# A change to a kernel

A Trainium2 kernel in Tile for eight cores. Each change is traced through the code before it is run; then its result is given, and at the end why.

## The inputs

From the reference program:

~~~python
kernel_name = 'mk_xattn_ffn_d2_seqx_r4_5add20'
~~~

The reference program's inputs, by name, type and shape, before any split over the cores:

~~~text
x: bfloat16 [4, 512, 256]
ctx_1024: bfloat16 [4, 512, 256]
L0_xattn_W_diff: bfloat16 [256, 256]
L0_xattn_b_diff: bfloat16 [256]
L0_xattn_ln_g: bfloat16 [256]
L0_xattn_ln_b: bfloat16 [256]
L0_xattn_W1: bfloat16 [1024, 256]
L0_xattn_b1: bfloat16 [1024]
L0_xattn_W2: bfloat16 [256, 1024]
L0_xattn_b2: bfloat16 [256]
L0_ffn_W_in: bfloat16 [256, 256]
L0_ffn_b_in: bfloat16 [256]
L0_ffn_W_gate: bfloat16 [256, 8]
L0_ffn_b_gate: bfloat16 [8]
L0_ffn_W1: bfloat16 [8, 256, 1024]
L0_ffn_b1: bfloat16 [8, 1024]
L0_ffn_W2: bfloat16 [8, 1024, 256]
L0_ffn_b2: bfloat16 [8, 256]
L0_ffn_W_out: bfloat16 [256, 256]
L0_ffn_b_out: bfloat16 [256]
L1_xattn_Wq: bfloat16 [256, 256]
L1_xattn_bq: bfloat16 [256]
L1_xattn_Wk: bfloat16 [256, 256]
L1_xattn_bk: bfloat16 [256]
L1_xattn_Wv: bfloat16 [256, 256]
L1_xattn_bv: bfloat16 [256]
L1_xattn_Wo: bfloat16 [256, 256]
L1_xattn_bo: bfloat16 [256]
L1_ffn_w_red: bfloat16 [256, 16]
L1_ffn_wg: bfloat16 [8, 16]
L1_ffn_W1: bfloat16 [8, 256, 512]
L1_ffn_b1: bfloat16 [8, 512]
L1_ffn_W2: bfloat16 [8, 512, 256]
L1_ffn_b2: bfloat16 [8, 256]
~~~

## The kernel

This version passes the check below. Parts that the changes do not touch are left out, as marked.

~~~python
import contextlib
import concourse.bass as bass
import concourse.tile as tile
from concourse import mybir
from concourse.masks import make_identity
ACT = mybir.ActivationFunctionType
OP = mybir.AluOpType
AX = mybir.AxisListType
F32 = mybir.dt.float32
F16 = mybir.dt.float16
BF = mybir.dt.bfloat16
P = 128
S_LIM = 75.0
def input_shard_spec():
    b = (("core_a", "core_b"), None, None)
    return {"x": b, "ctx_1024": b}
def kernel(tc, ins, outs):
    nc = tc.nc
    with (
        tc.tile_pool(name="wt", bufs=1) as wt,
        tc.tile_pool(name="act", bufs=1) as sb,
        tc.tile_pool(name="work", bufs=2) as wk,
        tc.tile_pool(name="big", bufs=4) as big,
        tc.tile_pool(name="tp", bufs=2, space=bass.MemoryType.PSUM) as tpp,
    ):
        body(nc, tc, ins, outs, wt, sb, wk, big, tpp)
def body(nc, tc, ins, outs, wt, sb, wk, big, tpp):
    pe, dve, act, pool, sp = nc.tensor, nc.vector, nc.scalar, nc.gpsimd, nc.sync
    pools = contextlib.ExitStack()
    psp = pools.enter_context(tc.tile_pool(name="ps", bufs=2, space=bass.MemoryType.PSUM))
    ppp = pools.enter_context(tc.tile_pool(name="pp", bufs=2, space=bass.MemoryType.PSUM))
    pss = pools.enter_context(tc.tile_pool(name="pss", bufs=1, space=bass.MemoryType.PSUM))
    def pp_():
        return ppp.tile([P, 512], F32, tag="pp", name="pp")
    def ps():
        return psp.tile([P, 512], F32, tag="ps", name="ps")
    def tp(dt=F16):
        return tpp.tile([P, 1024], dt, tag="tp", name="tp")
    order = contextlib.ExitStack()
    order.enter_context(tc.manual_schedule())
    half = wt.tile([P, 1], F32, name="half")
    pool.memset(half[:], 0.5)
    mhalf = wt.tile([P, 8], F32, name="mhalf")
    pool.memset(mhalf[:], -0.5)
    idf = wt.tile([P, P], F32, name="idf")
    make_identity(nc, idf[:])
    wqp = wt.tile([P, 2, 16, 32], BF, name="wqp")
    wkp = wt.tile([P, 2, 16, 32], BF, name="wkp")
    bqp = wt.tile([1, 16, 32], BF, name="bqp")
    bkp = wt.tile([1, 16, 32], BF, name="bkp")
# ... lines 51 to 53 left out
    ones = wt.tile([1, 512], F16, name="ones")
# ... lines 55 to 59 left out
    xt = sb.tile([P, 4, 256], BF, name="xt")
    ct = sb.tile([P, 4, 256], BF, name="ct")
# ... lines 62 to 64 left out
    warm = wt.tile([P, 1], F32, name="warm")
    act.activation(out=warm[:], in_=half[:], func=ACT.Tanh)
    def load_w(name, k, n, eng=sp, tag=None):
        t = wt.tile([P, k, n], BF, tag=tag or "w_" + name, name="w_" + name)
        eng.dma_start(out=t[:], in_=ins[name].rearrange("(k p) n -> p k n", p=P))
        return t
    def load_wT(name, k, n, src=None, dst=None):
        t = dst if dst is not None else wt.tile([P, k, n], BF, tag="wT_" + name, name="wT_" + name)[:]
        sp.dma_start_transpose(out=t, in_=ins[name][:, :] if src is None else src)
        return t
    row = {}
    def load_row(n, eng):
        t = wt.tile([1, 256], BF, name="row_" + n)
        eng.dma_start(out=t[:], in_=ins[n].rearrange("(o n) -> o n", o=1))
        row[n] = t[:]
    col_off = {}
    def load_cols(t, n, cnt, r, eng):
        src = ins[n]
        if len(src.shape) == 2:
            src = src.rearrange("e h -> (e h)")
        eng.dma_start(out=t[r:r + cnt, :], in_=src.rearrange("(k p) -> k p", p=P))
        col_off[n] = r
    def load_small(n, shape, src, eng=sp):
        t = wt.tile(shape, BF, name="s_" + n)
        eng.dma_start(out=t[:], in_=src)
        return t
    wdT = load_wT("L0_xattn_W_diff", 2, 256)
    ctT = sb.tile([P, 2, 512], BF, name="ctT")
# ... lines 93 to 97 left out
    bc = sb.tile([P, 3, 256], BF, name="bc")
# ... lines 99 to 101 left out
    rowsA = wt.tile([16, 128], BF, name="rowsA")
# ... lines 103 to 116 left out
    rowsB = wt.tile([96, 128], BF, name="rowsB")
# ... lines 118 to 120 left out
    for e in range(8):
        a = wt.tile([P, 2, 1024], BF, tag=f"mw1_{e}", name=f"mw1_{e}")
        sp.dma_start(out=a[:], in_=ins["L0_ffn_W1"][e].rearrange("(k p) n -> p k n", p=P))
        b = wt.tile([P, 8, 256], BF, tag=f"mw2_{e}", name=f"mw2_{e}")
# ... lines 125 to 136 left out
    id16 = wt.tile([P, P], F16, name="id16")
    dve.tensor_copy(out=id16[:], in_=idf[:])
    idb = wt.tile([P, P], BF, name="idb")
    dve.tensor_copy(out=idb[:], in_=idf[:])
    def rsqrt(out, in_, n):
        pool.tensor_tensor(out=out, in0=in_, in1=mhalf[0:in_.shape[0], 0:n], op=OP.pow)
    def ln_stats(src, n, tag, make=None):
        st = wk.tile([P, n, 6], F32, tag="st" + tag, name="st")
        mv = wk.tile([P, n, 2], F32, tag="mv" + tag, name="mv")
        ve = wk.tile([P, n], F32, tag="ve" + tag, name="ve")
        rs = wk.tile([P, n], F32, tag="rs" + tag, name="rs")
        def aggr(i):
            dve.bn_aggr(out=mv[:, i, :], in_=st[:, i, :])
            dve.tensor_scalar(out=ve[:, i:i + 1], in0=mv[:, i, 1:2], scalar1=1e-5, scalar2=None, op0=OP.add)
            rsqrt(rs[:, i:i + 1], ve[:, i:i + 1], 1)
# ... lines 152 to 158 left out
    LCLIP = -18.420680743952367
    CL = 256e-8
    TT = sb.tile([P, 2, 4, 256], F32, tag="T1", name="TT")
    TK, TQ = TT[:, 0], TT[:, 1]
    LL = sb.tile([P, 2, 4, 256], F16, tag="L8", name="LL")
    LK, LQ = LL[:, 0], LL[:, 1]
    sums = wk.tile([P, 8], F32, name="sums")
    S = wk.tile([P, 8], F32, name="S")
    lnS = wk.tile([P, 8], F32, name="lnS")
    lim = wk.tile([P, 8], F32, name="lim")
    shf = wk.tile([P, 4], F32, name="shf")
    rinv = wk.tile([P, 8], F32, name="rinv")
    ab = wk.tile([P, 2, 8], F32, name="ab")
    nmr = wk.tile([P, 4], F32, name="nmr")
    lr = sb.tile([P, 4, 256], F16, tag="lr", name="lr")
    diff = sb.tile([P, 2, 256], F16, name="diff")
    st = wk.tile([P, 4, 6], F32, name="st4")
    mv = wk.tile([P, 4, 2], F32, name="mv4")
    ve = wk.tile([P, 4], F32, name="ve4")
    rs = wk.tile([P, 4], F32, name="rs4")
    qown = sb.tile([P, 2, 256], F32, tag="ra", name="qown")
    base = sb.tile([P, 2, 256], F32, tag="rb", name="base")
    xb = sb.tile([P, 2, 256], F32, name="xb")
# ... lines 182 to 211 left out
    blk = wt.tile([P, P], BF, name="blk")
    pool.memset(blk[:], 0.0)
    hsel = wt.tile([P, 64], BF, name="hsel")
# ... lines 215 to 218 left out
    bq16 = wt.tile([1, 512], BF, name="bq16")
    pool.tensor_scalar(out=bq16[:], in0=bqpf, scalar1=0.0625, scalar2=None, op0=OP.mult)
    vA = sb.tile([P, 4, 16, 17], F16, name="vA")
    pool.memset(vA[:], 1.0)
    slot = wt.tile([P, 2, P], F16, name="slot")
    pool.iota(slot[:], pattern=[[P, 2], [1, P]], base=-512, channel_multiplier=0, allow_small_or_imprecise_dtypes=True)
    upper = wt.tile([P, P], F16, name="upper")
    pool.memset(upper[:], 1.0)
    pool.affine_select(out=upper[:], in_=upper[:], compare_op=OP.is_gt, fill=0.0, base=0, pattern=[[1, P]], channel_multiplier=-1)
    bq4 = wt.tile([4, 4, 32], BF, name="bq4")
    pool.memset(bq4[:], 0.0)
    sp.dma_start(out=bq4[:, :, 0:16], in_=ins["L1_xattn_bq"].rearrange("(g h d) -> g h d", h=4, d=16))
    blk4 = wt.tile([4, 512], F16, name="blk4")
# ... lines 232 to 234 left out
    allone = wt.tile([P, P], F16, name="allone")
    pool.memset(allone[:], 1.0)
    ecst = wt.tile([P, 16], F32, name="ecst")
    pool.memset(ecst[:], 2.718281828459045)
    vW = sb.tile([P, 4, 256], F16, name="vW")
# ... lines 240 to 243 left out
    kT = sb.tile([P, 4, 512], F16, name="kT")
    def kT_mm(g):
        p = ps()
        for d in range(2):
            pe.matmul(out=p[:], lhsT=wkpf[:, d, g * P:(g + 1) * P], rhs=ctT[:, d, :], start=(d == 0), stop=(d == 1))
        return p
# ... lines 250 to 257 left out
    for i in range(2):
        kp = wk.tile([P, 256], F32, name="kp")
        qp = wk.tile([P, 256], F32, name="qp")
# ... lines 261 to 268 left out
    diffT = sb.tile([P, 2, 256], F16, name="diffT")
# ... lines 270 to 272 left out
    lrT = sb.tile([P, 2, 512], F16, tag="lrT", name="lrT")
    psc = pss.tile([P, 2, 2, 256], F32, tag="pss", name="psc")
    mn = wk.tile([P, 3, 2], F32, name="mn")
    SC = 1.0 / (16.0 * 256.0)
# ... lines 277 to 303 left out
    wc0 = wt.tile([P, 2, 16], F16, name="wc0")
# ... lines 305 to 307 left out
    e0 = sb.tile([P, 2, 512], F16, tag="lr", name="e0")
    rsum = wk.tile([P, 2], F32, name="rsum")
    nri = wk.tile([P, 2], F32, name="nri")
    eT = sb.tile([P, 4, 256], F16, tag="lrT", name="eT")
    f = sb.tile([P, 2, 256], F32, tag="rc", name="f")
# ... lines 313 to 318 left out
    cols = {"A": wt.tile([P, 14], F32, name="colsA"), "B": wt.tile([P, 96], F32, name="colsB")}
# ... lines 320 to 331 left out
    pbk = tpp.tile([P, 512], F32, tag="tp", name="pbk")
# ... lines 333 to 337 left out
    bkc = wt.tile([P, 4], F32, name="bkc")
    act.copy(out=bkc[:], in_=pbk[:, 0:4])
    def kT_ev(g, p):
        act.activation(out=kT[:, g, :], in_=p[:], func=ACT.Identity, bias=bkc[:, g:g + 1])
    kT_ev(0, pk0)
    kT_ev(1, pk1)
    hn = sb.tile([P, 2, 256], F16, name="hn")
    hT = sb.tile([P, 2, 256], F16, name="hT")
    def make_f(i):
        dve.scalar_tensor_tensor(out=f[:, i, :], in0=pvs[i][:, 0:256], scalar=nri[:, i:i + 1], in1=base[:, i, :], op0=OP.mult, op1=OP.add)
# ... lines 348 to 352 left out
    def col(n, j):
        o = col_off[n] + j
        return cols["B" if n in ("L0_ffn_b1", "L1_ffn_b1") else "A"][:, o:o + 1]
    def transpose_tok(src16, evac):
        t = tp()
        for i in range(2):
            for d in range(2):
                pe.transpose(out=t[:, d * 256 + i * P:d * 256 + (i + 1) * P], in_=src16[:, i, d * P:(d + 1) * P], identity=id16[:])
        evac(t)
    def transpose_halves(src16, evacs):
        for d in range(2):
            t = tp()
            for i in range(2):
                pe.transpose(out=t[:, i * P:(i + 1) * P], in_=src16[:, i, d * P:(d + 1) * P], identity=id16[:])
            evacs[d](t[:, 0:256])
    def normed(src, mv, rs, out):
        for i in range(2):
            dve.tensor_scalar(out=out[:, i, :], in0=src[:, i, :], scalar1=mv[:, i, 0:1], scalar2=rs[:, i:i + 1], op0=OP.subtract, op1=OP.mult)
    normed(f, mv, rs, hn)
    binb = wt.tile([P, 2], BF, name="binb")
# ... lines 373 to 380 left out
    bg = wt.tile([1, 8], F32, name="bg")
    dve.tensor_tensor(out=bg[:], in0=p[0:1, 0:8], in1=bgate[:], op=OP.add)
    bgr = wt.tile([1, 16], F16, name="bgr")
    dve.tensor_copy(out=bgr[:, 0:8], in_=bg[:])
    dve.tensor_tensor(out=bgr[:, 8:16], in0=bg[:], in1=bgr[:, 0:8], op=OP.subtract)
    mid = sb.tile([P, 8, 256], F16, tag="T1", name="mid")
    po2 = pss.tile([P, 2, 512], F32, tag="pss", name="po2")
    for i in range(2):
        pe.matmul(out=po2[:, i, 0:256], lhsT=ones[:, 0:P], rhs=row["L0_xattn_b2"], start=True, stop=False)
    def mlp_w2(k2):
        for k in (2 * k2, 2 * k2 + 1):
            for i in range(2):
                pe.matmul(out=po2[:, i, 0:256], lhsT=mid[:, k, i * P:(i + 1) * P], rhs=wx2T[:, k, :], start=False, stop=(k == 7))
# ... lines 394 to 407 left out
    o = sb.tile([P, 2, 256], F32, tag="ra", name="o")
    def make_o(i):
        dve.tensor_tensor(out=o[:, i, :], in0=po2[:, i, 0:256], in1=f[:, i, :], op=OP.add)
    mv, rs = ln_stats(o, 2, "o", make_o)
    qq = wt.tile([P, 4, P], BF, name="qq")
    qf = sb.tile([P, 4, P], F32, tag="lr", name="qf")
# ... lines 414 to 431 left out
    kz = wk.tile([P, 4, 512], BF, name="kz", bufs=1)
    for g in range(4):
        if g % 2 == 0:
            kf = sb.tile([P, 2, 512], BF, tag=("lr", "lrT")[g // 2], name="kf")
# ... lines 436 to 439 left out
    x1 = sb.tile([P, 2, 256], F32, tag="rb", name="x1")
    for i in range(2):
        dve.scalar_tensor_tensor(out=o[:, i, :], in0=o[:, i, :], scalar=mv[:, i, 0:1], in1=bc[:, 1, :], op0=OP.subtract, op1=OP.mult)
    def make_x1(i, rs=rs):
        dve.scalar_tensor_tensor(out=x1[:, i, :], in0=o[:, i, :], scalar=rs[:, i:i + 1], in1=xb[:, i, :], op0=OP.mult, op1=OP.add)
    def logits(hiT, loT, wc, bias, lg):
        p = ps()
        for i in range(2):
            pi = p[:, i * 16:(i + 1) * 16]
            if bias is not None:
                pe.matmul(out=pi, lhsT=ones[:, 0:P], rhs=bias[:], start=True, stop=False)
            for d in range(2):
                pe.matmul(out=pi, lhsT=hiT[:, d, i * P:(i + 1) * P], rhs=wc[:, d, :], start=(bias is None and d == 0), stop=False)
            for d in range(2):
                pe.matmul(out=pi, lhsT=loT[:, d, i * P:(i + 1) * P], rhs=wc[:, d, :], start=False, stop=(d == 1))
        dve.tensor_reduce(out=lg[:], in_=p[:, 0:32].rearrange("p (i a e) -> p i e a", i=2, a=2), axis=AX.X, op=OP.add)
# ... lines 456 to 458 left out
    hi = wk.tile([P, 2, 256], F16, tag="xhi", bufs=1, name="xhi")
    lo = wk.tile([P, 2, 256], F16, tag="xlo", bufs=1, name="xlo")
    xc = wk.tile([P, 2, 256], F32, tag="xn", bufs=1, name="xc")
    for i in range(2):
        dve.tensor_scalar(out=hi[:, i, :], in0=x1[:, i, :], scalar1=mv[:, i, 0:1], scalar2=rs[:, i:i + 1], op0=OP.subtract, op1=OP.mult)
    hiT = sb.tile([P, 2, 256], F16, name="hiT")
    loT = sb.tile([P, 2, 256], F16, name="loT")
# ... lines 466 to 469 left out
    tT = sb.tile([P, 2, 256], F16, name="tT")
# ... lines 471 to 481 left out
    psp = pools.enter_context(tc.tile_pool(name="ps1", bufs=4, space=bass.MemoryType.PSUM, reuse_waits="tile"))
    accp = pools.enter_context(tc.tile_pool(name="accp", bufs=1, space=bass.MemoryType.PSUM))
    md0 = sb.tile([P, 8, 256], F16, tag="T1", name="md0")
# ... lines 485 to 497 left out
    lg = wk.tile([P, 2, 8], F32, tag="lg", name="lg")
    mx8 = wk.tile([P, 2, 8], F32, name="mx8")
    route = sb.tile([P, 2, 8], F32, name="route")
    ex = wk.tile([P, 2, 8], F32, name="ex")
    den = wk.tile([P, 2], F32, name="den")
    lgm = wk.tile([P, 2, 8], F32, name="lgm")
    msk = wk.tile([P, 2, 8], F16, name="msk")
    posx = sb.tile([P, 2, 8], F32, name="posx")
    t16 = sb.tile([P, 2, 256], F16, name="t16")
# ... lines 507 to 531 left out
    def ring(shape, name, bufs, part):
        return wk.tile(shape, F16, tag=name + "2" * part, bufs=1 if part else bufs, name=name)
    def onehot(e, part=0):
        oh = ring([P, 2, P], "oh", 4, part)
        for i in range(2):
            dve.tensor_scalar(out=oh[:, i, :], in0=slot[:, part, :], scalar1=posx[:, i, e:e + 1], scalar2=None, op0=OP.is_equal)
        ohs[e] = oh
    def weigh(e, part=0):
        ohw = ring([P, 2, P], "ohw", 4, part)
        pool.tensor_tensor(out=ohw[:], in0=ohs[e][:] if e else id16[:].unsqueeze(1).to_broadcast([P, 2, P]), in1=route[:, :, e:e + 1].to_broadcast([P, 2, P]), op=OP.mult)
        ohws[e] = ohw
    def gather_x(e, part=0):
        p = ps()
        for d in range(2):
            for i in range(2):
                pe.matmul(out=p[:, d * P:(d + 1) * P], lhsT=t16[:, i, d * P:(d + 1) * P], rhs=ohs[e][:, i, :], start=(i == 0), stop=(i == 1))
        xe = ring([P, 2, P], "xe", 3, part)
        act.copy(out=xe[:].rearrange("p a b -> p (a b)"), in_=p[:, 0:256])
        xes[e] = xe
    def first(e, part=0):
        md = sb.tile([P, 8, P], F16, tag="L8", name="md") if part else big.tile([P, 8, P], F16, tag="big", name="md")
# ... lines 553 to 566 left out
    def second(e, part=0):
        p = ps()
        for k in range(8):
            pe.matmul(out=p[:, 0:256], lhsT=mdl[e][:, k, :], rhs=mw2[e][:, k, :], start=(k == 0), stop=(k == 7))
        y = ring([P, 256], "y", 3, part)
        act.copy(out=y[:], in_=p[:, 0:256])
        ys[e] = y
    def turn(e, part=0):
        if not part:
            sel[e] = ring([P, 256], "sel", 4, 0)
            sp.dma_start_transpose(out=sel[e][:].rearrange("p (i n) -> p i n", i=2), in_=ohws[e][:].rearrange("p i n -> p (i n)"))
            return
        t = tp()
        for i in range(2):
            pe.transpose(out=t[:, i * P:(i + 1) * P], in_=ohws[e][:, i, :], identity=id16[:])
        s = ring([P, 256], "sel", 3, part)
        dve.tensor_copy(out=s[:], in_=t[:, 0:256])
        sel[e] = s
    accP = [accp.tile([P, 512], F32, tag=f"accP{d}", name=f"accP{d}") for d in range(2)]
    def scatter(e, last=False):
        for d in range(2):
            pe.matmul(out=accP[d][:, 0:256], lhsT=ys[e][:, d * P:(d + 1) * P], rhs=sel[e][:], start=False, stop=last)
    onehot(1)
    onehot(2)
    y0 = wk.tile([P, 2, 256], F16, name="y0", bufs=1)
    def dense_w2(i):
        p = ps()
        for k in range(8):
            pe.matmul(out=p[:, 0:256], lhsT=md0[:, k, i * P:(i + 1) * P], rhs=mw2[0][:, k, :], start=(k == 0), stop=(k == 7))
        act.copy(out=y0[:, i, :], in_=p[:, 0:256])
# ... lines 597 to 602 left out
    r16 = wk.tile([P, 2, 8], F16, tag="r16", name="r16")
# ... lines 604 to 607 left out
    cnt = wt.tile([1, 16], F32, name="cnt")
# ... lines 609 to 613 left out
    cnt8 = wt.tile([1, 8], F32, name="cnt8")
    dve.tensor_tensor(out=cnt8[:], in0=cnt[:, 0:8], in1=cnt[:, 8:16], op=OP.add)
    cmax = wt.tile([1, 1], F32, name="cmax")
    dve.reduce_max(out=cmax[:], in_=cnt8[:, 1:8], axis=AX.X)
    fits = wt.tile([1, 1], mybir.dt.int32, name="fits")
    dve.tensor_scalar(out=fits[:], in0=cmax[:], scalar1=128.5, scalar2=None, op0=OP.is_lt)
    rT = sb.tile([8, 256], F16, name="rT")
# ... lines 621 to 634 left out
    for e in range(1, 8):
# ... lines 636 to 660 left out
        if e == 2:
            wgf = wt.tile([8, 16], F32, name="wgf")
            wgs = wt.tile([8, 16], F32, name="wgs")
            wss = wt.tile([8, 1], F32, name="wss")
            wrs = wt.tile([8, 1], F32, name="wrs")
# ... lines 666 to 670 left out
        if e == 3:
            p = ps()
            pe.transpose(out=p[0:16, 0:8], in_=wgf[:], identity=idf[0:8, 0:8])
            wgT = wt.tile([16, 8], F32, name="wgT")
# ... lines 675 to 678 left out
            wredT = wt.tile([16, 2, P], F32, name="wredT")
            dve.tensor_copy(out=wredT[:].rearrange("p a b -> p (a b)"), in_=t[0:16, 0:256])
        if e == 4:
# ... lines 682 to 684 left out
            wc1 = wt.tile([P, 2, 16], F16, name="wc1")
# ... lines 686 to 688 left out
        if e == 5:
            n2 = wt.tile([16, 1], F32, name="n2")
# ... lines 691 to 694 left out
        if e == 6:
            n2m = wt.tile([1, 1], F32, name="n2m")
# ... lines 697 to 699 left out
            safe = wt.tile([1, 1], mybir.dt.int32, name="safe")
# ... lines 701 to 703 left out
        if e in (2, 3, 4, 5):
            j = e - 2
            if j < 2:
                kz_ = wt.tile([P, 4, 512], F16, tag=("wT_L0_xattn_W1", "wT_L0_xattn_W2")[j], name="kTz")[:]
            else:
                if j == 2:
                    kz23 = sb.tile([P, 2, 4, 512], F16, tag="T1", name="kTz")
# ... lines 711 to 719 left out
    accT = sb.tile([P, 2, 2, P], F16, name="accT")
# ... lines 721 to 724 left out
    for e in range(8):
        a = wt.tile([P, 2048], BF, tag=f"mw1_{e}", name=f"nw_{e}")
# ... lines 727 to 733 left out
    psp = pools.enter_context(tc.tile_pool(name="psb", bufs=2, space=bass.MemoryType.PSUM, reuse_waits="tile"))
    wide = [contextlib.ExitStack() for _ in range(2)]
    ps2 = [wide[s].enter_context(tc.tile_pool(name=f"ps2{s}", bufs=1, side=("right", "left")[s], space=bass.MemoryType.PSUM, reuse_waits="tile")) for s in range(2)]
    turns = [0, 0]
    def tpf():
        return tpp.tile([P, 512], F32, tag="tp", name="tpf")
    def ps_pair():
        turns[0] += 1
        return ps2[(turns[0] - 1) % 2].tile([P, 2, 4, P], F32, tag="ps2", name="ps2")
    x2 = sb.tile([P, 2, 256], F32, tag="rc", name="x2")
    xa = sb.tile([P, 2, 256], F16, name="xa")
    xaT = sb.tile([P, 2, 2, P], F16, name="xaT")
    qT = sb.tile([P, 2, 4, P], F16, name="qT")
    stt = sb.tile([P, 2, 4, 6], F32, name="stt")
    mvv = sb.tile([P, 2, 4, 2], F32, name="mvv")
    vee = sb.tile([P, 2, 4], F32, name="vee")
    rss = sb.tile([P, 2, 4], F32, name="rss")
    def stats1(src, i, s):
        dve.bn_stats(out=stt[:, i, s, :], in_=src)
        dve.bn_aggr(out=mvv[:, i, s, :], in_=stt[:, i, s, :])
        dve.tensor_scalar(out=vee[:, i, s:s + 1], in0=mvv[:, i, s, 1:2], scalar1=1e-5, scalar2=None, op0=OP.add)
        rsqrt(rss[:, i, s:s + 1], vee[:, i, s:s + 1], 1)
        return mvv[:, i, s, 0:1], rss[:, i, s:s + 1]
    def tr1(src, dst):
        t = tp()
        for d in range(2):
            pe.transpose(out=t[:, d * P:(d + 1) * P], in_=src[:, d * P:(d + 1) * P], identity=id16[:])
        dve.tensor_copy(out=dst.rearrange("p d n -> p (d n)"), in_=t[:, 0:256])
    def fold_max(i):
        with tc.If(is_safe == 0, preferred_fallthrough_block=False):
            nm = sb.tile([P, 16, 32], F16, tag="nm", name="nm")
            pool.memset(nm[:], 0.0)
            mx = sb.tile([P, 16], F32, tag="mx", name="mx")
            p = ps()
            for h in range(16):
                g, j = h // 4, h % 4
                pe.matmul(out=p[:], lhsT=qT[32 * j:32 * j + 32, i, g, :], rhs=kT[32 * j:32 * j + 32, g, :], start=True, stop=True)
                dve.reduce_max(out=mx[:, h:h + 1], in_=p[:], axis=AX.X)
            dve.tensor_scalar(out=nm[:, :, 16], in0=mx[:], scalar1=-1.0, scalar2=None, op0=OP.mult)
            t = tp()
            for g in range(4):
                pe.transpose(out=t[:, g * P:(g + 1) * P], in_=nm[:, g * 4:g * 4 + 4, :].rearrange("p h d -> p (h d)"), identity=id16[:])
            dve.tensor_tensor(out=qT[:, i].rearrange("p g n -> p (g n)"), in0=qT[:, i].rearrange("p g n -> p (g n)"), in1=t[:, 0:512], op=OP.add)
    def scores(i, u):
        g, j0 = u // 2, (u % 2) * 2
        p = ps_pair()
        for k in range(4):
            for jj in range(2):
                j = j0 + jj
                pe.matmul(out=p[:, jj, k, :], lhsT=kTz[j][:, g, k * P:(k + 1) * P], rhs=qT[:, i, g, :], start=True, stop=True)
        pt = big.tile([P, 2, 4, P], BF, tag="big", name="pt")
        act.activation(out=pt[:].rearrange("p j k n -> p (j k n)"), in_=p[:].rearrange("p j k n -> p (j k n)"), func=ACT.Exp, scale=0.25)
        return pt
    def pv(i, u, pt, po):
        for jj in range(2):
            h = (u // 2) * 4 + (u % 2) * 2 + jj
            for k in range(4):
                pe.matmul(out=po[:, h * 17:(h + 1) * 17], lhsT=pt[:, jj, k, :], rhs=vA[:, k, h, :], start=(k == 0), stop=(k == 3))
    rden = sb.tile([P, 2, 16], F32, name="rden")
    cx16 = sb.tile([P, 2, 256], F16, name="cx16")
    cxT = sb.tile([P, 2, 2, P], F16, name="cxT")
    x3 = sb.tile([P, 2, 256], F32, name="x3")
    hi1 = sb.tile([P, 2, 256], F16, name="hi1")
    lo1 = sb.tile([P, 2, 256], F16, name="lo1")
    xc1 = sb.tile([P, 2, 256], F32, tag="rb", name="xc1")
    hT1 = sb.tile([P, 2, 2, P], F16, name="hT1")
    lT1 = sb.tile([P, 2, 2, P], F16, name="lT1")
    lg1 = sb.tile([P, 2, 8], F32, name="lg1")
    gate = sb.tile([P, 2, 8], F32, name="gate")
    gT = sb.tile([8, 2, P], F16, name="gT")
    sm1 = sb.tile([P, 2, 40], F32, name="sm1")
    g16 = sb.tile([P, 2, 8], F16, name="g16")
    acc1 = sb.tile([P, 2, 256], F32, tag="ra", name="acc1")
    def post_chain(i, po):
        pov = po[:, 0:272].rearrange("p (h d) -> p h d", d=17)
        dve.reciprocal(out=rden[:, i, :], in_=pov[:, :, 16])
        dve.tensor_tensor(out=cx16[:, i, :].rearrange("p (h d) -> p h d", d=16), in0=pov[:, :, 0:16], in1=rden[:, i, :].unsqueeze(2).to_broadcast([P, 16, 16]), op=OP.mult)
        yield 0.9
        tr1(cx16[:, i, :], cxT[:, i])
        yield 0.8
        p = tpf()
        pe.matmul(out=p[:, 0:256], lhsT=ones[:, 0:P], rhs=row["L1_xattn_bo"], start=True, stop=False)
        for d in range(2):
            pe.matmul(out=p[:, 0:256], lhsT=cxT[:, i, d, :], rhs=wo_[:, d, :], start=False, stop=(d == 1))
        dve.tensor_tensor(out=x3[:, i, :], in0=p[:, 0:256], in1=x2[:, i, :], op=OP.add)
        m, r = stats1(x3[:, i, :], i, 1)
        dve.tensor_scalar(out=xc1[:, i, :], in0=x3[:, i, :], scalar1=m, scalar2=None, op0=OP.subtract)
        dve.tensor_scalar(out=hi1[:, i, :], in0=x3[:, i, :], scalar1=m, scalar2=r, op0=OP.subtract, op1=OP.mult)
        yield 2.8
        tr1(hi1[:, i, :], hT1[:, i])
        dve.scalar_tensor_tensor(out=lo1[:, i, :], in0=xc1[:, i, :], scalar=r, in1=hi1[:, i, :], op0=OP.mult, op1=OP.subtract)
        yield 0.9
        tr1(lo1[:, i, :], lT1[:, i])
        yield 0.8
        p = tpf()
        n = 0
        for src in (hT1, lT1):
            for d in range(2):
                pe.matmul(out=p[:, 0:16], lhsT=src[:, i, d, :], rhs=wc1[:, d, :], start=(n == 0), stop=(n == 3))
                n += 1
        dve.tensor_reduce(out=lg1[:, i, :], in_=p[:, 0:16].rearrange("p (a e) -> p e a", a=2), axis=AX.X, op=OP.add)
        mx, lm, ex1, sm = sm1[:, i, 0:8], sm1[:, i, 8:16], sm1[:, i, 16:24], sm1[:, i, 24:25]
        dve.reduce_max(out=mx[:, 0:1], in_=lg1[:, i, :], axis=AX.X)
        dve.tensor_scalar(out=lm, in0=lg1[:, i, :], scalar1=mx[:, 0:1], scalar2=None, op0=OP.subtract)
        pool.tensor_tensor(out=ex1, in0=ecst[:, 0:8], in1=lm, op=OP.pow)
        yield 2.5
        dve.reduce_sum(out=sm, in_=ex1, axis=AX.X)
        dve.reciprocal(out=sm, in_=sm)
        dve.tensor_scalar(out=gate[:, i, :], in0=lm, scalar1=0.0, scalar2=sm, op0=OP.is_ge, op1=OP.mult)
        dve.tensor_copy(out=g16[:, i, :], in_=gate[:, i, :])
    gbc = sb.tile([P, 2, P], F16, name="gbc")
    mdw = sb.tile([P, 2, 4, P], F16, tag="lrT", name="mdw")
    def weigh_last(ee):
        dve.tensor_tensor(out=mdw[:, ee], in0=md[7][:, ee], in1=gbc[:, ee:ee + 1, :].to_broadcast([P, 4, P]), op=OP.mult)
    def b2_t(i):
        t = tp()
        pe.transpose(out=t[0:8, 0:P], in_=g16[:, i, :], identity=id16[:])
        if i == 1:
            for ee in range(2):
                pe.transpose(out=t[:, (1 + ee) * P:(2 + ee) * P], in_=g16[:, 1, 6 + ee:7 + ee].to_broadcast([P, P]), identity=id16[:])
        dve.tensor_copy(out=gT[:, i, :], in_=t[0:8, 0:P])
        if i == 1:
            dve.tensor_copy(out=gbc[:].rearrange("p e n -> p (e n)"), in_=t[:, P:3 * P])
    def b2_mm(i):
        p = tpf()
        pe.matmul(out=p[:, 0:256], lhsT=gT[:, i, :], rhs=nb2[:], start=True, stop=True)
        dve.tensor_tensor(out=acc1[:, i, :], in0=p[:, 0:256], in1=acc1[:, i, :], op=OP.add)
    mine = [sb.tile([P, 256], BF, name=f"mine{i}") for i in range(2)]
    def moe1_w1(i, pr, tick):
        p = [w1p[1 - pr % 2].tile([P, 4, P], F32, tag="w1p", name="w1p") for _ in range(2)]
        md = big.tile([P, 2, 4, P], F16, tag="big", name="md1")
        for ee in (1, 0):
            e = 2 * pr + ee
            for k in range(4):
                for d in range(2):
                    pe.matmul(out=p[ee][:, k, :], lhsT=nw1[e][:, d, k * P:(k + 1) * P], rhs=hT1[:, i, d, :], start=(d == 0), stop=(d == 1))
                if ee == 0:
                    tick(0.262)
            if ee and pr % 2 == 0:
                xh = wk.tile([P, 4, P], F16, tag="xh", name="xh")
                o = col_off["L1_ffn_b1"] + (2 * pr + 1) * 4
                dve.tensor_tensor(out=xh[:], in0=p[1][:], in1=cols["B"][:, o:o + 4].unsqueeze(2).to_broadcast([P, 4, P]), op=OP.add)
        for ee in (1, 0) if pr % 2 else (0,):
            for k in range(4):
                act.activation(out=md[:, ee, k, :], in_=p[ee][:, k, :], func=ACT.Gelu, bias=col("L1_ffn_b1", (2 * pr + ee) * 4 + k))
        if pr % 2 == 0:
            act.activation(out=md[:, 1].rearrange("p k n -> p (k n)"), in_=xh[:].rearrange("p k n -> p (k n)"), func=ACT.Gelu)
        return md
    def moe1_w2(i, pr, md, tick):
        if (i, pr) == (1, 3):
            p = w1p[1].tile([P, 512], F32, tag="w1p", name="w2p")[:, 0:256]
            for ee in (1, 0):
                for k in range(4):
                    pe.matmul(out=p, lhsT=mdw[:, ee, k, :], rhs=nw2[6 + ee][:, k, :], start=(ee == 1 and k == 0), stop=(ee == 0 and k == 3))
            return p
        p = ps()
        parts = [p[:, 0:256], p[:, 256:512]]
        for ee in range(2):
            for k in range(4):
                pe.matmul(out=parts[ee], lhsT=md[:, ee, k, :], rhs=nw2[2 * pr + ee][:, k, :], start=(k == 0), stop=(k == 3))
                tick(0.131)
        return parts
    def moe1_acc(i, pr, p):
        if (i, pr) == (1, 3):
            dve.tensor_tensor(out=mine[1][:], in0=p, in1=acc1[:, 1, :], op=OP.add)
            return
        for ee in range(2):
            e = 2 * pr + ee
            dst = mine[i][:] if e == 7 else acc1[:, i, :]
            dve.scalar_tensor_tensor(out=dst, in0=p[ee], scalar=gate[:, i, e:e + 1], in1=x3[:, i, :] if e == 0 else acc1[:, i, :], op0=OP.mult, op1=OP.add)
    class Chain:
        def __init__(self, gen):
            self.gen, self.t, self.due, self.done, self.steps = gen, 0.0, 0.0, False, 0
            self.step()
        def step(self):
            self.steps += 1
            try:
                self.due = self.t + next(self.gen)
            except StopIteration:
                self.done = True
        def tick(self, dt):
            self.t += dt
            if not self.done and self.t >= self.due:
                self.step()
        def until(self, steps):
            while self.steps < steps and not self.done:
                self.step()
        def finish(self):
            while not self.done:
                self.step()
    pq = ps_pair()
    pxs = [ps()[:, 0:256] for i in range(2)]
    for i in range(2):
        pe.matmul(out=pxs[i], lhsT=ones[:, 0:P], rhs=row["L0_ffn_b_out"], start=True, stop=False)
    for i in range(2):
        for d in range(2):
            pe.matmul(out=pxs[i], lhsT=accT[:, i, d, :], rhs=wout[:, d, :], start=False, stop=(d == 1))
    def q_bias(out):
        pe.matmul(out=out, lhsT=bq4[:].rearrange("g h d -> g (h d)"), rhs=blk4[:], start=True, stop=False)
    def q_mm(out, i, g):
        for d in range(2):
            pe.matmul(out=out[:, g * P:(g + 1) * P], lhsT=wqpf[:, d, g * P:(g + 1) * P], rhs=xaT[:, i, d, :], start=False, stop=(g == 3 and d == 1))
    pq0 = pq[:, 0].rearrange("p g n -> p (g n)")
    pq1 = tpf()
    q_bias(pq0)
    q_bias(pq1[:])
    def make_x2(i):
        dve.tensor_tensor(out=x2[:, i, :], in0=pxs[i], in1=x1[:, i, :], op=OP.add)
    mr = [None, None]
    t = tp()
    tx = [t[:, 0:256], t[:, 256:512]]
    def normed_T(i):
        dve.tensor_scalar(out=xa[:, i, :], in0=x2[:, i, :], scalar1=mr[i][0], scalar2=mr[i][1], op0=OP.subtract, op1=OP.mult)
        for d in range(2):
            pe.transpose(out=tx[i][:, d * P:(d + 1) * P], in_=xa[:, i, d * P:(d + 1) * P], identity=id16[:])
        (dve.tensor_copy if i else act.copy)(out=xaT[:, i].rearrange("p d n -> p (d n)"), in_=tx[i])
    make_x2(0)
    mr[0] = stats1(x2[:, 0, :], 0, 0)
    make_x2(1)
    dve.bn_stats(out=stt[:, 1, 0, :], in_=x2[:, 1, :])
    normed_T(0)
    dve.bn_aggr(out=mvv[:, 1, 0, :], in_=stt[:, 1, 0, :])
    dve.tensor_scalar(out=vee[:, 1, 0:1], in0=mvv[:, 1, 0, 1:2], scalar1=1e-5, scalar2=None, op0=OP.add)
    rsqrt(rss[:, 1, 0:1], vee[:, 1, 0:1], 1)
    mr[1] = mvv[:, 1, 0, 0:1], rss[:, 1, 0:1]
    for g in range(4):
        q_mm(pq0, 0, g)
    act.copy(out=qT[:, 0].rearrange("p g n -> p (g n)"), in_=pq0)
    normed_T(1)
    fold_max(0)
    q_mm(pq1, 1, 0)
    units = [(i, u) for i in range(2) for u in range(8)]
    po = [ps(), None]
    pts = {}
    def issue(n):
        if n < len(units):
            i, u = units[n]
            if (i, u) == (1, 0):
                fold_max(1)
            pts[n] = scores(i, u)
    of = outs[0].rearrange("b n d -> (b n) d").rearrange("(r i p) d -> i p r d", p=P, i=2)
    def gather(src, dst, n, tag):
        every = sb.tile([P, 8, n], BF, tag=tag, name="every")
        with tc.collective(replica_groups=[list(range(8))], shared_outs=[every[:]], sems=1) as cc:
            (recv,) = cc.sems
            cc.remote_dma_broadcast_einops(every[:], src[:], remote_sem=recv, repeat="R p f -> S p R f")
            cc.wait_inc(recv, 16, acquire=[every[:]])
        sp.dma_start(out=dst, in_=every[:])
    def tick(dt):
        for c in chs:
            c.tick(dt)
    md, pw = {}, {}
    LEAD = 3
    def w1(n):
        if n < 8:
            chs[n // 4].until(4)
            md[n] = moe1_w1(n // 4, n % 4, tick)
    def accumulate(n):
        chs[n // 4].finish()
        moe1_acc(n // 4, n % 4, pw.pop(n))
    issue(0)
    issue(1)
    for g in range(1, 4):
        q_mm(pq1, 1, g)
    dve.tensor_copy(out=qT[:, 1].rearrange("p g n -> p (g n)"), in_=pq1[:])
    chs = []
    for n, (i, u) in enumerate(units[:-1]):
        issue(n + 2)
        if (i, u) == (1, 0):
            po[1] = ps()
            chs.append(Chain(post_chain(0, po[0])))
        pv(i, u, pts.pop(n), po[i])
        if i == 1 and chs[0].steps < 5:
            chs[0].tick(0.95)
    w1p = [None, None]
    def to_w1p(s):
        wide[s].close()
        w1p[s] = pools.enter_context(tc.tile_pool(name=f"w1p{s}", bufs=2, side=("right", "left")[s], space=bass.MemoryType.PSUM, reuse_waits="tile"))
    to_w1p(1)
    w1(0)
    to_w1p(0)
    pv(1, 7, pts.pop(15), po[1])
    chs.append(Chain(post_chain(1, po[1])))
    for n in range(1, LEAD):
        w1(n)
    for n in range(8):
        i, pr = n // 4, n % 4
        if n == 2:
            accumulate(1)
        if n == 3:
            b2_mm(0)
        pw[n] = moe1_w2(i, pr, md.pop(n), tick)
        if pr and n not in (2, 5):
            accumulate(n - 1)
        if n == 1:
            b2_t(0)
        if n == 4:
            chs[1].finish()
            b2_t(1)
        w1(n + LEAD)
        if n == 4:
            accumulate(4)
            b2_mm(1)
        if n in (5, 6):
            weigh_last(1 if n == 5 else 0)
        if pr == 3:
            accumulate(n)
            gather(mine[i], of[i], 256, ("L8", "T1")[i])
    order.close()
    pools.close()
~~~

## The check

Each version is built for the chip and then run in the instruction-level simulator with its race detector on. The run must end, and the outputs must be finite and agree with the reference within bounds. A version can fail by a data race, a semaphore race, a deadlock, NaN or inf, wrong values, a read of memory that it has not written, or a refusal by the build. The simulator fills memory that was never written with NaN and refuses most reads of bytes that still belong to an earlier tile. Tile gives a tile its slot at its first write; tiles of one tag take their slots in the order in which the code first writes them, while other ready work may be reordered; a deadlock over slots is found when the kernel is built.

## Change 1, to the kernel above

~~~diff
--- before.py
+++ after.py
@@ -959,9 +959,8 @@
     for g in range(4):
         q_mm(pq0, 0, g)
     act.copy(out=qT[:, 0].rearrange("p g n -> p (g n)"), in_=pq0)
+    fold_max(0)
     normed_T(1)
-    fold_max(0)
-    q_mm(pq1, 1, 0)
     units = [(i, u) for i in range(2) for u in range(8)]
     po = [ps(), None]
     pts = {}
@@ -993,7 +992,7 @@
         moe1_acc(n // 4, n % 4, pw.pop(n))
     issue(0)
     issue(1)
-    for g in range(1, 4):
+    for g in range(4):
         q_mm(pq1, 1, g)
     dve.tensor_copy(out=qT[:, 1].rearrange("p g n -> p (g n)"), in_=pq1[:])
     chs = []
~~~

### Trace

**Step 1. The diff, hunk by hunk.**
- Hunk 1 puts `fold_max(0)` in front of `normed_T(1)`. It touches tag "tp" of `tpp` (PSUM, `bufs=2`), tag "ps" of the `psb` pool (`bufs=2`), `qT[:, 0]`, `xa[:, 1]`, `xaT[:, 1]` and `tx[1]`. It also removes `q_mm(pq1, 1, 0)`.
- Hunk 2 changes the loop after `issue(1)` from `range(1, 4)` to `range(4)`, so the g = 0 columns of `pq1` are written there.

**Step 2. Is the accumulation in `pq1` still whole?** `q_bias(pq1[:])` writes all 512 columns with `start=True`. Each `q_mm(pq1, 1, g)` then adds 2 matmuls on columns g·128 to g·128+127 with `start=False`, and the last has `stop=True` at g = 3, d = 1. After the change the trips g = 0, 1, 2, 3 all run after `issue(1)` and before `dve.tensor_copy(out=qT[:, 1]...`, which reads `pq1`. All four column groups receive 2 additions. No other `start=True` targets that bank while `pq1` is live, because two live tiles do not share a bank. The Trainium skill's PSUM page says a matmul without `first_mm` adds where the bit is set, and the bias set it in every column. The values hold.

**Step 3. Do the two early scores need the moved matmul?** `issue(0)` and `issue(1)` are units (0, 0) and (0, 1). `scores` reads `qT[:, 0]`, written by `act.copy` from `pq0` before either moved call. `pq1` feeds only `qT[:, 1]`, first read at unit (1, 0), n = 8. Nothing here depends on `q_mm(pq1, 1, 0)`.

**Step 4. Operands of `fold_max(0)` at its new place.** It reads `qT[:, 0]` and `kT`, and adds to `qT[:, 0]`. The `act.copy` that writes `qT[:, 0]` stands directly in front. Neither `xaT[:, 1]` nor `x2` is touched, so no data value from `normed_T(1)` is missing.

**Step 5. Does `ps()` inside the If find a slot?** In `psb` the two tiles behind `pxs` hold both slots. Their last readers are `make_x2(0)` and `make_x2(1)`, both earlier. `po[0] = ps()` comes after. One slot is available to `p = ps()`, so this tag closes.

**Step 6. Which tiles of tag "tp" are live at `fold_max(0)`?** `tp()` and `tpf()` both draw on `tpp` with `tag="tp"`, `bufs=2`. By first write:
- `pq1 = tpf()`, first written by `q_bias(pq1[:])`: one slot.
- `t = tp()` with `tx = [t[:, 0:256], t[:, 256:512]]`, first written by the transposes in `normed_T(0)`: the other slot.
- inside `fold_max(0)`, `t = tp()`, first written by `pe.transpose(out=t[:, g * P:(g + 1) * P], in_=nm...`: a third tile.

The third tile can start only once one of the first two is released, and a release waits for every accessor of the tile.

**Step 7. Release points before the change.** The outer `t` had its last accesses in `normed_T(1)`: two transposes into `tx[1]` and `dve.tensor_copy` out of it. These stood ahead of `fold_max(0)`, so the third tile took that slot while `pq1` kept its own.

**Step 8. Release points after the change.** `normed_T(1)` follows the If, so the outer `t` still has two writes and one read ahead. `pq1` has 8 matmuls and the copy to `qT[:, 1]` ahead, also behind the If. Neither slot is free at the transposes within the If. Those transposes wait for a release that comes only after instructions behind them.

**Step 9. Can reordering rescue it?** The transposes of `normed_T(1)` would have to move in front of the If. The body runs under `order.enter_context(tc.manual_schedule())`, which keeps the written order, and an If is scheduled as one discrete unit that does not mix with outside work. On the TensorE queue the transposes into `tx[1]` stand behind the If's own transposes. The runtime condition `is_safe == 0` does not help either: the slot must be assigned when the kernel is built, whether or not the branch is taken. The suspicion becomes a cycle: third tile → release of outer `t` → `normed_T(1)` → end of the If → third tile. The same holds through `pq1`.

**Step 10. The later call, `fold_max(1)`.** It is reached in `issue(8)`, when n = 6. By then `pq1` has been copied out and the outer `t` is done, so its `tp()` would find a slot. Only the first call is affected.

**Step 11. Weighing.** The arithmetic move of `q_mm` is sound. The move of `fold_max(0)` asks for a third live tile from a two-slot tag, with both holders' last accesses behind it. This does not depend on timing or data. The expected first failure is a slot deadlock reported at the build.

Verdict before the run: it deadlocks (chance of passing: 4 in 100).

### Result

The version deadlocked.

~~~text
concourse.bass_interp.DeadlockException: Deadlock detected!
Tile tp_1813 (needed by I-1775, BassTileConditionalBlock from kernel.py::763) is waiting for a slot of tag 'tp' (without tag= or offset=, a tile's tag is its name) of pool 'tp' (bufs=2); all of that tag's slots are held by tp_1751, tpf_1748.
If the tiles on a line above must be live at the same time, raise bufs= for their tag or give some of them another tag.
Core 0, ins I-1819, InstTensorScalarPtr from kernel.py::946 deadlocked waiting for instruction I-1775, BassTileConditionalBlock from kernel.py::763 to start in instruction I-1819
Core 0, ins I-1820, InstMatmult from kernel.py::948 deadlocked waiting for instruction I-1819, InstTensorScalarPtr from kernel.py::946 to complete in instruction I-1820
Core 0, ins I-1820, InstMatmult from kernel.py::948 deadlocked waiting for instruction I-1775, BassTileConditionalBlock from kernel.py::763 to start in instruction I-1820
Core 0, ins I-1821, InstMatmult from kernel.py::948 deadlocked waiting for instruction I-1819, InstTensorScalarPtr from kernel.py::946 to complete in instruction I-1821
Core 0, ins I-1821, InstMatmult from kernel.py::948 deadlocked waiting for instruction I-1820, InstMatmult from kernel.py::948 to start in instruction I-1821
Core 0, ins I-1822, InstTensorCopy from kernel.py::949 deadlocked waiting for instruction I-1821, InstMatmult from kernel.py::948 to complete in instruction I-1822
Core 0, ins I-1822, InstTensorCopy from kernel.py::949 deadlocked waiting for instruction I-1820, InstMatmult from kernel.py::948 to complete in instruction I-1822
Core 0, ins I-1822, InstTensorCopy from kernel.py::949 deadlocked waiting for instruction I-1819, InstTensorScalarPtr from kernel.py::946 to start in instruction I-1822
Core 0, ins I-1825, InstMatmult from kernel.py::783 deadlocked waiting for instruction I-1818, InstTensorTensor from kernel.py::776 to complete in instruction I-1825
Core 0, ins I-1825, InstMatmult from kernels/tile_own_e14f03067e
~~~

## Trying a fix

Step 8 found it: tp_1813 is the transpose tile inside conditional I-1775; tp_1751 is the outer `t`, tpf_1748 is `pq1`. I-1819 to I-1822, lines 946 to 949, are `normed_T(1)`, still owing accesses to tp_1751. Each `normed_T` call needs its own tile, released before the If.

~~~diff
--- before.py
+++ after.py
@@ -941,11 +941,10 @@
         dve.tensor_tensor(out=x2[:, i, :], in0=pxs[i], in1=x1[:, i, :], op=OP.add)
     mr = [None, None]
-    t = tp()
-    tx = [t[:, 0:256], t[:, 256:512]]
     def normed_T(i):
+        t = tp()
         dve.tensor_scalar(out=xa[:, i, :], in0=x2[:, i, :], scalar1=mr[i][0], scalar2=mr[i][1], op0=OP.subtract, op1=OP.mult)
         for d in range(2):
-            pe.transpose(out=tx[i][:, d * P:(d + 1) * P], in_=xa[:, i, d * P:(d + 1) * P], identity=id16[:])
-        (dve.tensor_copy if i else act.copy)(out=xaT[:, i].rearrange("p d n -> p (d n)"), in_=tx[i])
+            pe.transpose(out=t[:, d * P:(d + 1) * P], in_=xa[:, i, d * P:(d + 1) * P], identity=id16[:])
+        (dve.tensor_copy if i else act.copy)(out=xaT[:, i].rearrange("p d n -> p (d n)"), in_=t[:, 0:256])
     make_x2(0)
     mr[0] = stats1(x2[:, 0, :], 0, 0)
~~~

With `pq1` in one slot, the other passes from the tile of `normed_T(0)`, done at its `act.copy`, to the If's tile and then to the tile of `normed_T(1)`. At most two are live, and no PSUM is added. Tag "ps" stays as step 5 counted. The new risk is slot reuse across the join of the If, a pattern already present for `fold_max(1)`; a hidden second fault looks unlikely. Chance of passing: 93 in 100.

The patched version passed the check.

The run confirms that the build orders all instructions and the values hold with `fold_max(0)` still ahead of `normed_T(1)`; the patched version was not run on a chip. The patch cures the fault for the check and gives up no part of the change. "Each `normed_T` call needs its own tile, released before the If" is too wide: only the first call's tile is released there; the second is first written behind the If.

## Why change 1 failed

A tile keeps its slot until its last access, so where `manual_schedule()` keeps the written order and all slots of a tag are held, a conditional block that first writes another tile of the tag needs one holder whose accesses are all ahead of it. The rule comes from the pool's `bufs=2`, the release rule of step 6 and the message. Before the change `normed_T(1)` stood ahead of `fold_max(0)`, so the shared outer `t` was finished when the block asked for its slot.

On a chip. The build stops while the instructions are being ordered, so no program exists and nothing reaches a chip.

The trace in hindsight. The forecast was right, and by the real cause. Steps 6 to 9 decided it, and they hold. Recounted: `pq1` has 4 × 2 = 8 additions ahead, and `issue(8)` falls at n = 6.

Step 9 rested partly on how the builder treats `manual_schedule()` and an If that may not be taken; the result settles that no reordering rescued the version and that the slot was demanded with no branch decided. The patched version keeps both hunks and passes, which bears out steps 2 and 3 on the moved `q_mm`, and steps 5 and 10 on the slots of tag "ps" and of the later `fold_max(1)`. `is_safe` is set in lines left out, so the run does not show whether the body of the If was executed; for the values inside it, step 4 rests on the printed code. The trace named no second fault, and none showed.

To carry over. When a block that allocates from a small tag is moved ahead of the last access to a live tile of that tag, count the tiles of the tag held at the new place, including those allocated through another helper (`tp()` and `tpf()` here), and, where they fill `bufs=`, check that one of them has its last access ahead of the block. A tile shared by two calls on either side of the block can be split into one tile per call.
